# A change to a kernel

A Trainium2 kernel in Tile. Each change is traced through the code before it is run; then its result is given, and at the end why.

## The inputs

From the reference program:

~~~python
kernel_name = 'mk_gnn_preln_d1_gnn_r8_0cdbfd'
_drawn_inputs = setup_inputs
def setup_inputs(seed: int=0):
    np.random.seed(seed)
    _w = jnp.asarray
    def _rec_inputs():
        import jax
        import jax.numpy as jnp
        _gk = jax.random.key(seed)
        x = -0.0008691 + 1 * jax.random.normal(jax.random.fold_in(_gk, 1), (6250, 128), jnp.float32)
        _s = jax.random.randint(jax.random.fold_in(_gk, 2), (100000,), 0, 6250, jnp.int32)
        _d = jax.random.randint(jax.random.fold_in(_gk, 3), (100000,), 0, 6250, jnp.int32)
        _loop = jnp.arange(6250, dtype=jnp.int32)
        src = jnp.concatenate([_s, _d, _loop])
        dst = jnp.concatenate([_d, _s, _loop])
        _o = jnp.argsort(dst, stable=True)
        src = src[_o]
        dst = dst[_o]
        return (x, src, dst)
    x, src, dst = _rec_inputs()
    def _L0_gnn_setup():
        import jax, jax.numpy as jnp
        import numpy as np
        N_NODES = 1250
        N_EDGES = 80000
        IN_CH = 128
        OUT_CH = 128
        key = jax.random.key(seed)
        k1, k2, k3, k4 = jax.random.split(key, 4)
        x = jax.random.normal(k1, (N_NODES, IN_CH), dtype=jnp.float32)
        edge_index = jax.random.randint(k2, (2, N_EDGES), 0, N_NODES, dtype=jnp.int64)
        bound = 1.0 / np.sqrt(2 * IN_CH)
        W = jax.random.uniform(k3, (OUT_CH, 2 * IN_CH), dtype=jnp.float32, minval=-bound, maxval=bound)
        b = jax.random.uniform(k4, (OUT_CH,), dtype=jnp.float32, minval=-bound, maxval=bound)
        return {'x': x, 'W': W, 'b': b, 'edge_index': edge_index}
    _L0_gnn_all = _L0_gnn_setup()
    _L0_gnn_in = {k: v for k, v in _L0_gnn_all.items() if k in ('W', 'b')}
    del _L0_gnn_all
    return {'x': x, 'src': src, 'dst': dst, 'L0_gnn_W': _L0_gnn_in['W'], 'L0_gnn_b': _L0_gnn_in['b']}
def setup_inputs(seed=0):
    import zlib
    import numpy as np
    out = dict(_drawn_inputs(seed))
    spreads = {}
    factors = {}
    for name, (base, spread) in spreads.items():
        noise = np.random.default_rng([zlib.crc32(name.encode()), seed]).standard_normal(out[name].shape)
        drawn = base * np.exp(spread * noise) if base else spread * noise
        out[name] = jnp.asarray(drawn.astype(out[name].dtype))
    for name, factor in factors.items():
        out[name] = (out[name] * factor).astype(out[name].dtype)
    return out
~~~

## The kernel

This version passes the check below. Parts that the changes do not touch are left out, as marked.

~~~python
import math
from contextlib import ExitStack
import concourse.bass as bass
import concourse.tile as tile
from concourse import mybir
from concourse.masks import make_identity
F32 = mybir.dt.float32
F32R = mybir.dt.float32r
F16 = mybir.dt.float16
BF16 = mybir.dt.bfloat16
I32 = mybir.dt.int32
I16 = mybir.dt.int16
# ... lines 13 to 16 left out
P = 128
FMAX = float.fromhex("0x1.fffffep+127")
FMAXR = float.fromhex("0x1.ffep+127")
VMAX = 1.0e30
WMAX = 1.0e30
EPS = 1e-5
MAGIC = 12582912.0
L = 125
LD = 49
WIN = 1792
# ... lines 27 to 36 stand in the diff
TL = 10
UL = 6
MID = 62
SQ = 64
WN = 14
PB = 12
DB = PB + 13
def divisor_near(n, target, most):
    return min((d for d in range(1, most + 1) if n % d == 0), key=lambda d: abs(d - target))
def gnn_kernel(tc, x, src, dst, W, b, out):
    nc = tc.nc
    N, C = x.shape
    E = src.shape[0]
    Q = N // L
# ... lines 51 to 65 stand in the diff
    T_ = nc.tensor
    S_ = nc.sync
    NPAD = P * LD
    def at(ap, offset, pattern):
        return bass.AP(tensor=ap.tensor, offset=ap.offset + offset, ap=pattern)
    def gather(o, table, idx):
        G_.indirect_dma_start(out=o, out_offset=None, in_=table,
                              in_offset=bass.IndirectOffsetOnAxis(ap=idx, axis=0))
    def iota(o, pattern, base, mult):
        G_.iota(o, pattern=pattern, base=base, channel_multiplier=mult, allow_small_or_imprecise_dtypes=True)
    with ExitStack() as ctx:
        const = ctx.enter_context(tc.tile_pool(name="const", bufs=1))
        dram = ctx.enter_context(tc.tile_pool(name="dram", bufs=1, space=DRAM))
# ... lines 79 to 81 left out
        M = dram.tile([P * (GR + 2), C], F32, name="M")
        M_v = M.rearrange("(k p) c -> p k c", p=P)
        bad = const.tile([1, 1], I32, name="bad")
        ident = const.tile([P, P], F32, name="ident")
# ... lines 86 to 88 left out
        with ExitStack() as body:
            body.enter_context(tc.manual_schedule())
            keep = body.enter_context(tc.tile_pool(name="keep", bufs=1))
            identb = keep.tile([P, P], BF16, name="identb")
# ... lines 93 to 95 left out
            X = keep.tile([P, Q * C], F32, name="X")
# ... lines 97 to 100 left out
            TQ, TD, TV = (T3[:, i] for i in range(3))
            Vb = [keep.tile([P, 512], F16, name=f"Vb{i}") for i in range(2)]
            zero = keep.tile([P, 512], BF16, name="zero")
            ridx = keep.tile([P, GR], I32, name="ridx")
            slim = keep.tile([P, GR], F32, name="slim")
            lane_dl = keep.tile([P, NS], I32, name="lane_dl")
            badc = keep.tile([P, 32], F32, name="badc")
            ones = keep.tile([P, P], F32, name="ones")
            nbias = keep.tile([P, LD + 1], F32, name="nbias")
            ends = keep.tile([P, LD + 1], F32, name="ends")
# ... lines 111 to 114 left out
            over_ = keep.tile([P, 1], F32, name="over_")
            mend_i = keep.tile([P, 1], I32, name="mend_i")
            mend = keep.tile([P, C], F32, name="mend")
            none = keep.tile([P, C], F32, name="none")
            state = {"gathered": 0, "ran": 0, "prev": None}
            def ring(i):
                s = i % GB * U * C
                return X[:, s:s + U * C].rearrange("p (u c) -> p u c", c=C)
# ... lines 123 to 129 stand in the diff
                k = state["ran"]
                state["ran"] = k + 1
                i, j = divmod(k, U)
                G = ring(i)
                if state["prev"] is not None:
                    V.scalar_tensor_tensor(G[:, j], state["prev"], slim[:, k:k + 1], G[:, j],
                                           op0=ALU.min, op1=ALU.max)
                state["prev"] = G[:, j]
# ... lines 138 to 145 stand in the diff
                ps_t = pre.enter_context(tc.tile_pool(name="ps_t", bufs=2, space=PSUM))
                ps_m = pre.enter_context(tc.tile_pool(name="ps_m", bufs=2, space=PSUM))
                dup_ = ps_d.tile([P, 2048], F32, name="dup")
                dup = dup_[:, :WIN]
                idle = dup_[:, WIN:]
                win0 = T3.rearrange("p t b s -> p (t b s)").bitcast(I32)[:, :2 * HWIN]
                for c0 in (0, HWIN):
                    e = S_ if c0 == 0 else A_
                    for p0, p1, o in ((1, 113, STEP - HWIN), (113, P - 1, 113 * STEP - HWIN), (0, 1, 0),
                                      (P - 1, P, E - 2 * HWIN)):
                        e.dma_start(win0[p0:p1, c0:c0 + HWIN], at(dst, o + c0, [[STEP, p1 - p0], [1, HWIN]]))
# ... lines 157 to 161 left out
                xs = X[:L].rearrange("l (q c) -> l q c", c=C)
                def load_x(q0):
                    for e, (p0, p1) in zip((S_, S_), PARTS):
                        e.dma_start(xs[p0:p1, q0:q0 + GQ], x_l[p0:p1, q0:q0 + GQ])
                load_x(0)
                S_.dma_start(w_sb, W)
                for r in (0, 32):
                    S_.dma_start(bsrc[r:r + 1], at(b, 0, [[C, 1], [1, C]]))
# ... lines 170 to 173 left out
                G_.affine_select(out=startc, in_=startc, compare_op=ALU.not_equal, fill=float(HWIN), base=0,
                                 pattern=[[1, 1]], channel_multiplier=1)
                G_.affine_select(out=startc, in_=startc, compare_op=ALU.not_equal, fill=float(E - HWIN), base=1 - P,
                                 pattern=[[1, 1]], channel_multiplier=1)
# ... lines 178 to 185 left out
                G_.affine_select(out=wrow, in_=wrow, compare_op=ALU.is_ge, fill=-2.0, base=SQ - 1,
                                 pattern=[[0, L + 1]], channel_multiplier=-1)
                G_.memset(wmask, 0.0)
                for step_, base in ((1, 0), (1, SQ)):
                    G_.affine_select(out=wmask, in_=wmask, compare_op=ALU.not_equal, fill=1.0, base=base,
                                     pattern=[[step_, Q]], channel_multiplier=-1)
# ... lines 192 to 207 left out
                KA = pool.tile([P, 64 + WIN], I16, name="KA")
                KB = pool.tile([P, 64 + WIN], I16, name="KB")
                dlc_ = pool.tile([P, 64 + WIN + 2], BF16, name="dlc_")
                dlc = dlc_[:, 64:64 + WIN]
                V.memset(badc, 0.0)
# ... lines 213 to 224 left out
                for v in Vb:
                    V.memset(v, 0.0)
                    V.memset(v[32:64], 1.0)
                def make_sel(q0, q1):
                    V.tensor_tensor(Sel[:, q0:q1],
                                    wmask[:, q0:q1].rearrange("k (q o) -> k q o", o=1).to_broadcast([P, q1 - q0, L + 1]),
                                    wrow.rearrange("k (o m) -> k o m", o=1).to_broadcast([P, q1 - q0, L + 1]), ALU.mult)
                make_sel(0, 30)
# ... lines 233 to 238 stand in the diff
                junk = [t[:, 64:].bitcast(BF16) for t in (KA, KB)]
                for i in range(2):
                    A_.activation(junk[i][:, :HWIN], win0[:, i * HWIN:i * HWIN + HWIN], AF.Sign, scale=2.0, bias=nthr2,
                                  accum_out=sums[:, i:i + 1])
                A_.activation(mrow16[:, 0], mrow[:, 0], AF.Square, bias=half)
                A_.activation(mrow[:, 1], mrow[:, 0], AF.Square, scale=2.0, bias=half)
                V.scalar_tensor_tensor(begin, sums[:, 0:1], -0.5, startc, op0=ALU.mult, op1=ALU.add)
                V.scalar_tensor_tensor(begin, sums[:, 1:2], -0.5, begin, op0=ALU.mult, op1=ALU.add)
                V.tensor_scalar_min(begin, begin, float(E - WIN))
                V.tensor_copy(begin_i, begin)
                swin = pool.tile([P, WIN + 8], I32, name="swin")
                pk = pool.tile([P, OV + WIN], I32, name="pk")
                dwin = pk[:, OV:]
                big_ = pool.tile([P, OV + WIN], F32, name="big")
                big = big_[:, :WIN]
                gather(swin[:, :WIN], src.rearrange("(e o) -> e o", o=1), begin_i[:, 0:1])
                gather(dwin, dst.rearrange("(e o) -> e o", o=1), begin_i[:, 0:1])
# ... lines 256 to 259 left out
                def moments(q0, q1):
                    for q in range(q0, q1):
# ... lines 262 to 282 left out
                T_.transpose(p[:, :C], w_sb[:, C:], ident)
                T_.transpose(p[:, C:2 * C], w12, ident)
                A_.copy(wT, p[:, :2 * C])
                moments(0, GQ)
                scales(0, GQ)()
                V.tensor_copy(identb, ident)
                neg = pool.tile([P, P], BF16, name="neg")
                V.tensor_scalar_mul(neg, identb, -100.0)
                negb = pool.tile([P, P], BF16, name="negb")
                V.tensor_scalar_mul(negb, identb, -1.0)
                for r in range(2):
                    S_.dma_start(Bp[L:L + 1, r].bitcast(F32), at(frow, r * C, [list(frow.ap[0]), [0, Q], [1, C]]))
                S_.dma_start(M_v[:, 0], none)
                V.tensor_copy(IQ, row[:, 0, :Q].rearrange("p (q o) -> p q o", o=1).to_broadcast([P, Q, NBLK]))
                V.tensor_copy(IL, row[:, 1, :LD].rearrange("p (q o) -> p q o", o=1).to_broadcast([P, LD, NBLK]))
                for i in range(NBLK):
                    V.tensor_scalar_add(IW[:, :, i], row[:, 1, :WN], float(near[i]))
                V.tensor_scalar(nbias, row[:, 0], -2.0, -1.0, op0=ALU.mult, op1=ALU.add)
                for j, w_ in enumerate((swin, dwin)):
                    S_.dma_start(SC[j:j + 1], w_[:1, :1])
                for q0 in range(GQ, Q, GQ):
                    load_x(q0)
                kk = pool.tile([P, NS], F32, name="kk")
# ... lines 306 to 313 stand in the diff
                pos_h = pool.tile([P, 1], F32, name="pos_h")
                obias = pool.tile([P, 1], F32, name="obias")
                G_.memset(pos_h, 0.5)
                G_.memset(obias, -100.5)
                cnt_x = pool.tile([P, 1], F32, name="cnt_x")
                dpad = pool.tile([P, 1], F32, name="dpad")
                body_m = pool.tile([P, 1], F32, name="body_m")
                for t_, all_, last in ((cnt_x, 2 * LD - WIN, 2 * (LASTD + 1) - WIN), (dpad, LD + 1, LD + 2), (body_m, 1, 0)):
                    G_.memset(t_, float(all_))
                    G_.affine_select(out=t_, in_=t_, compare_op=ALU.not_equal, fill=float(last), base=1 - P,
                                     pattern=[[1, 1]], channel_multiplier=1)
                S_.dma_start(at(Bt, N * C, [[C, NPAD - N], [1, C]]), zero[:NPAD - N, :2 * C].bitcast(F32))
                fl = pool.tile([P, 2 * NBLK], F32, name="fl")
                fin_ = big[:, :2 * C]
                def finite(t, n_, m_, c):
                    for v, op, o in ((VMAX, ALU.is_lt, badc[:m_, c:c + 1]), (-VMAX, ALU.is_gt, badc[:m_, c + 1:c + 2])):
                        V.tensor_scalar(fin_[:m_, :n_], t, v, None, op0=op, op1=ALU.add, accum_out=o)
                        V.tensor_scalar(o, o, -1.0, float(n_), op0=ALU.mult, op1=ALU.add)
                def found():
                    V.tensor_tensor(fl[:, :1], sums[:, :1], sums[:, 1:], ALU.add)
                    V.tensor_tensor(fl[:, :1], fl[:, :1], fl[:, :1], ALU.mult)
                    V.tensor_scalar(fl[:, :1], fl[:, :1], float((2 * HWIN - 1) ** 2), None, op0=ALU.is_ge)
                    V.scalar_tensor_tensor(badc[:, 8:9], lane, 1.0, fl[:, :1], op0=ALU.is_ge, op1=ALU.mult)
# ... lines 337 to 341 left out
                def apart():
                    V.tensor_copy(bs[:, :P], spread.pop("p")[:1, :P])
                    V.tensor_tensor(bs[:, P:2 * P - 1], bs[:, 1:P], bs[:, :P - 1], ALU.subtract)
                    V.tensor_scalar(bs[:, 2 * P:3 * P - 1], bs[:, P:2 * P - 1], float(WIN), None, op0=ALU.is_ge, op1=ALU.add,
                                    accum_out=badc[:1, 9:10])
# ... lines 347 to 353 left out
                NP_ = Q // 2
                steps = [dict() for _ in range(NP_)]
                stage = acc[:L, :4 * GQ * C].rearrange("l (g q c) -> l g q c", g=4, c=C)
# ... lines 357 to 360 left out
                def turn(k):
                    pt = ps_t.tile([P, 2, P], F32, name="pt")
                    for j in range(2):
                        T_.transpose(pt[:, j, :L], hs[k % 2][:, j], ident[:L, :L])
                    A_.copy(hT[k % 2][:, :, :L], pt[:, :, :L])
                def where(k):
                    g, o = divmod(2 * k, GQ)
                    return g % 2, o
                def product(k):
                    pm = steps[k]["pm"] = ps_m.tile([P, 2, 2 * C], F32, name="pm")
                    T_.matmul(pm[:L], bsel, brow.rearrange("k (o c) -> k o c", o=1).to_broadcast([P, 2, 2 * C]),
                              start=True, stop=False)
                    for j in range(2):
                        T_.matmul(pm[:L, j], hT[k % 2][:, j, :L], wT, start=False, stop=j == 1)
                    if k + 1 < NP_:
                        scaled(k + 1)
                    g, o = where(k)
                    A_.copy(Bp[:L, 0, 2 * k:2 * k + 2], pm[:L, :, :C])
                    A_.copy(stage[:, g, o:o + 2], pm[:L, :, :C])
                def add_x(q0):
                    G_.dma_start(out=XA_l[:, q0:q0 + GQ], in_=x_l[:, q0:q0 + GQ], accum_op=ALU.add)
                def remainder(k):
                    pm = steps[k].pop("pm")
                    g, o = where(k)
                    T_.matmul(pm[:L, :, :C], negI[:L, :L], Bp[:L, 0, 2 * k:2 * k + 2], start=False, stop=True,
# ... lines 386 to 400 stand in the diff
                scaled(0)
                ln(2)
                vm = pool.tile([P, WIN], BF16, name="vm")
                q16 = pool.tile([P, WIN], BF16, name="q16")
                q2 = eq[2].bitcast(I16)
                d16 = pool.tile([P, WIN], I16, name="d16")
                s16 = pool.tile([P, WIN], I16, name="s16")
                sq = swin[:, :WIN]
                A_.activation(big, sq, AF.Identity, scale=1.0 / Q, bias=kbias)
                A_.activation(s16, sq, AF.Identity, bias=nthr)
                V.tensor_scalar(d16, dwin, nthr, None, op0=ALU.add)
                V.tensor_scalar(dlc, d16, 0.0, float(LD + 1), op0=ALU.max, op1=ALU.min)
                dlc64 = eq[0].bitcast(I16)
                lq = eq[1].bitcast(I16)
                V.tensor_scalar(dlc64, dlc, 64.0, None, op0=ALU.mult)
                V.tensor_scalar(vm, big, MAGIC, -(MAGIC + L), op0=ALU.add, op1=ALU.add)
                V.tensor_scalar(lq, vm, float(-Q), None, op0=ALU.mult)
                V.tensor_tensor(q2, s16, lq, ALU.add)
                V.tensor_tensor(KA[:, 64:], dlc64, q2, ALU.add)
                ln(2)
                A_.activation(big, sq, AF.Copy, scale=float(1 << PB))
                ln(2)
                V.tensor_copy(dlc_[:, 64 + WIN:64 + WIN + 1], dpad)
                V.tensor_scalar(q16, q2, nthr, float(-Q * L), op0=ALU.subtract, op1=ALU.add)
                ticks = {"n": 0}
                def keep_on(n, first=False):
                    for i in range(n):
                        T_.matmul(idle, identb, zero[:, :256], start=first and i == 0, stop=True, skip_group_check=True)
# ... lines 429 to 456 left out
                def far():
                    e = count(identb, last=True)
                    V.tensor_tensor(e, dlc, dlc_[:, 64 - SH - 1:64 - SH - 1 + WIN], ALU.is_equal)
                    flush(1)
                def outside(v):
                    e = count(neg)
                    V.tensor_scalar(e, dlc, v, None, op0=ALU.is_equal)
                    flush(1)
                def mine():
                    V.tensor_tensor(own, dlc, s16, ALU.is_equal)
                    def mm():
                        for c0 in range(0, WIN, 512):
                            c1 = min(c0 + 512, WIN)
                            T_.matmul(dup[:, c0:c1], neg, own[:, c0:c1], start=False, stop=False)
                    queue.append(mm)
                    flush(1)
                among = {i: [] for i in range(SH + 1)}
                among[5] += [lambda: A_.copy(KB[:, 64:], KA[:, 63:63 + WIN])]
                among[10] += [mine]
                among[12] += [lambda: outside(0.0), lambda: outside(float(LD + 1))]
                among[15] += [lambda: V.scalar_tensor_tensor(dwin, dlc, float(1 << DB), big, op0=ALU.mult, op1=ALU.add)]
                among[4] += [sel_rows]
                later = {}
                for q0, at_ in ((GQ, (1, 2, 3, 5)), (2 * GQ, (8, 10, 11, 13)), (3 * GQ, (17, 19, 20, 22)),
                                (4 * GQ, (26, 28, 29, 31))):
                    among[at_[0]].append(lambda a=q0: moments(a, a + GQ // 2))
# ... lines 483 to 489 stand in the diff
                    for f in among[i]:
                        f()
# ... lines 492 to 501 stand in the diff
                less = junk[0]
                for i in range(2):
# ... lines 504 to 536 stand in the diff
                    s = 1 << i
                    parts = ((0, OV + WIN - s),)
# ... lines 539 to 550 stand in the diff
                    for j in range(NBLK):
                        T_.matmul(pt[:, :, j], s[:, j * P:(j + 1) * P], identb[:, h0:h1], start=True, stop=True)
                    A_.copy(t[:, h0:h1], pt)
                own_n = pool.tile([P, 4], F32, name="own_n")
                def own_last(j):
                    c0, c1 = j * 512, min(j * 512 + 512, WIN)
                    n = c1 - c0
                    p = ps_m.tile([P, 512], F32, name="pm")
                    T_.matmul(p[:, :n], identb, dlc[:, c0:c1], start=True, stop=False)
                    T_.matmul(p[:, :n], negb, dlc_[:, 65 + c0:65 + c1], start=False, stop=False)
# ... lines 561 to 605 stand in the diff
                make_sel(40, Q)
                for r in range(2):
                    S_.dma_start(Sel[KROW + r:KROW + r + 1],
                                 at(mrow16, r * (L + 1), [list(mrow16.ap[0]), [0, Q], [1, L + 1]]))
                tick(8)
                spread_begin()
                finite(w_sb, 2 * C, P, 18)
                finite(bsrc[:1], C, 1, 20)
# ... lines 614 to 621 stand in the diff
                dl_b = dlc.rearrange("p (b s) -> p b s", s=P)
                V.tensor_tensor(fl[:, :NBLK], dl_b[:, :, 0], IW[:, 0], ALU.is_lt)
                V.tensor_scalar_min(fl[:, NBLK:], dl_b[:, :, P - 1], float(LD))
                V.tensor_tensor(fl[:, NBLK:], fl[:, NBLK:], IW[:, WN - 1], ALU.is_gt)
                V.tensor_reduce(badc[:, 7:8], fl, axis=mybir.AxisListType.X, op=ALU.add)
                V.tensor_tensor(badc[:, 7:8], badc[:, 7:8], body_m, ALU.mult)
                for v, op, o in ((VMAX, ALU.is_lt, badc[:L, 16:17]), (-VMAX, ALU.is_gt, badc[:L, 17:18])):
                    V.tensor_scalar(fin_[:L, :Q], mv[:, :, 1], v, None, op0=op, op1=ALU.add, accum_out=o)
                    V.tensor_scalar(o, o, -1.0, float(Q), op0=ALU.mult, op1=ALU.add)
# ... lines 631 to 633 left out
                V.tensor_copy(sdl_f, sdl[:, :1])
                V.tensor_scalar(mask[:, :GR], sdl, sdl_f, None, op0=ALU.is_equal, op1=ALU.add, accum_out=heads[:, :1])
                V.scalar_tensor_tensor(heads[:, 1:], heads[:, :1], float(P), lane, op0=ALU.mult, op1=ALU.add)
                p = ps_m.tile([P, 512], F32, name="pm")
                T_.matmul(p[:P - 1, :1], ident[:, 1:], heads[:, 1:], start=True, stop=True)
                V.tensor_scalar(badc[:, 5:6], heads[:, :1], float(MENDK), None, op0=ALU.is_gt)
                V.memset(mend_i, 0)
                V.tensor_copy(mend_i[:P - 1], p[:P - 1, :1])
                S_.dma_start(bb, at(b, 0, [[0, L], [1, C]]))
            with ExitStack() as main:
# ... lines 644 to 701 left out
                def square(t):
# ... lines 703 to 705 left out
                    for j in range(2):
                        src_ = pv[SQ * j:SQ * j + Q, :, j]
                        k0, k1 = SQ * j, SQ * j + Q
# ... lines 709 to 724 left out
                fill = {"most": 6}
# ... lines 726 to 765 left out
                wait, early = 3, 12
                def get_rows(limit):
                    n = 0
                    while to_get and n < limit and state["ran"] >= min(to_get[0][1] + U, GR):
                        d, k1 = to_get.pop(0)
                        gather(R[:, d], M[:(k1 + 1) * P, :], last_e[:, d:d + 1])
                        n += 1
                def more_rows(to):
                    n = 0
                    while len(between) > fill["most"]:
                        between.pop(0)()
                    while True:
                        if state["gathered"] < NG and state["ran"] > (state["gathered"] - GB + 1) * U:
                            gather_group()
                            get_rows(2)
                            if state["gathered"] == MENDK // U + GB + 2:
                                gather(mend, M[:(MENDK + 1) * P, :], mend_i[:, 0:1])
                            continue
                        if state["ran"] < min(to, GR, state["gathered"] * U):
                            if n and between:
                                between.pop(0)()
                            stream_step()
                            n += 1
                            continue
                        break
                counted = two.tile([P, max(NS // 2, 5 * LD + 1)], F32, name="counted", bufs=1)
# ... lines 792 to 807 stand in the diff
                    V.tensor_scalar(last_e, idx, lane, None, op0=ALU.add)
                def judge():
                    z = ps_z.tile([P, 512], F32, name="z")
                    T_.matmul(z[:1, :32], ones[:, :1], badc, start=True, stop=True)
                    bsum = two.tile([1, 1], F32, name="bsum", bufs=1)
                    V.tensor_reduce(bsum, z[:1, :32], axis=mybir.AxisListType.X, op=ALU.add)
                    V.tensor_copy(bad, bsum)
                more_rows(10)
                for k, (t, i) in enumerate(pairs):
# ... lines 817 to 824 left out
                    for j in range(2):
                        for e in range(2):
                            T_.matmul(ps[:, j, :n], Bp[:, e, i + j], oh[j][:, :n], start=e == 0, stop=e == 1)
                    a = acc2[:, :, :n]
                    if i == 0:
                        o = acc[:, c0:c0 + n].rearrange("c (o n) -> c o n", o=1).to_broadcast([P, 2, n])
# ... lines 831 to 833 left out
                    more_rows(GR * (k + 1 - wait) // (len(pairs) - wait - early))
# ... lines 835 to 837 left out
                    if t in (1, 2):
                        c = (t - 1) * (Q // 2) + i // 2
                        A_.activation(counted.bitcast(BF16)[:, :NS], lane_dl, AF.Sign, scale=2.0, bias=nbias[:, c:c + 1],
                                      accum_out=ends[:, c:c + 1])
# ... lines 842 to 844 left out
                        judge()
                more_rows(GR)
                get_rows(LD)
                xa = X[:, :LD * C].rearrange("p (d c) -> p d c", c=C)
                for d0, d1 in ((0, LASTD), (LASTD, LD)):
                    for p0, p1 in ((0, 112), (112, P if d0 == 0 else P - 1)):
                        S_.dma_start(xa[p0:p1, d0:d1], at(XA, (p0 * LD + d0) * C, [[LD * C, p1 - p0], [1, (d1 - d0) * C]]))
# ... lines 852 to 859 stand in the diff
                    for j in range(m):
                        T_.transpose(p[:, j], acc_v[:, d0 + j], ident)
                    r = R[:, d0:d1]
                    V.tensor_tensor(r, r, p[:, :m], ALU.max)
                    V.tensor_tensor(r[:pl], r[:pl], xa[:pl, d0:d1], ALU.add)
                    for e, p0, p1 in ((S_, 0, 112), (A_, 112, pl)):
                        e.dma_start(at(out, (p0 * LD + d0) * C, [[LD * C, p1 - p0], [1, m * C]]), r[p0:p1])
        EB = divisor_near(E, P, P)
        beyond = nc.values_load(bad[0:1, 0:1], min_val=0, max_val=1 << 24)
        with tc.If(beyond > 0):
            with tc.tile_pool(name="any", bufs=1) as pool, tc.tile_pool(name="any2", bufs=2) as work, \
# ... lines 871 to 874 left out
                for n in range(Q):
# ... lines 876 to 878 left out
                    T_.transpose(p[:, :L], t, ident[:L, :L])
                    V.tensor_copy(BT[:, n * L:(n + 1) * L], p[:, :L])
                sd = pool.tile([1, 2, EB], I32, name="sd")
                with tc.For_i(0, E // EB, 1) as i:
                    nc.sync.dma_start(sd[:, 0], src.rearrange("(i e) -> i e", e=EB)[bass.ds(i, 1), :])
                    nc.sync.dma_start(sd[:, 1], dst.rearrange("(i e) -> i e", e=EB)[bass.ds(i, 1), :])
                    for e in range(EB):
                        s, d = (nc.values_load(sd[0:1, a, e:e + 1], engines=[mybir.EngineType.DVE],
                                               min_val=0, max_val=N - 1) for a in range(2))
                        to = best[:, bass.ds(d, 1)]
# ... lines 889 to 918 left out
def kernel(**inputs):
# ... lines 920 to 924 left out
    for name in _INS:
        a = np.ascontiguousarray(inputs[name])
        arrays[f"in_{name}"] = a
        args.append(nc.dram_tensor(f"in_{name}", a.shape, mybir.dt.from_np(a.dtype), kind="ExternalInput").ap())
    args.append(nc.dram_tensor("out_x", inputs["x"].shape, F32, kind="ExternalOutput").ap())
# ... lines 930 to 933 left out
~~~

## The check

Each version is built for the chip and then run in the instruction-level simulator with its race detector on. The run must end, and the outputs must be finite and agree with the reference within bounds. A version can fail by a data race, a semaphore race, a deadlock, NaN or inf, wrong values, a read of memory that it has not written, or a refusal by the build. The simulator fills memory that was never written with NaN and refuses most reads of bytes that still belong to an earlier tile. Tile gives a tile its slot at its first write; tiles of one tag take their slots in the order in which the code first writes them, while other ready work may be reordered; a deadlock over slots is found when the kernel is built.

## Change 1, to the kernel above

~~~diff
--- before.py
+++ after.py
@@ -27,10 +27,10 @@
 NBLK = WIN // P
 HWIN = 1024
 SH = 41
-NS = 560
+NS = 556
 ST = 576
 OV = 136
-GR = 424
+GR = 420
 MENDK = 64
 U = 8
 GB = 6
@@ -51,15 +51,20 @@
     assert C == P and Q * L == N and Q <= 50 and P * LD >= N and E >= 2 * HWIN and N < 1 << DB - PB
     KROW = 50
     GQ = 10
-    NG = GR // U
-    assert GR % U == 0 and NS == GR + OV and 2 * (WIN + OV) <= 1 << PB
+    NG = -(-GR // U)
+    assert NS == GR + OV and 2 * (WIN + OV) <= 1 << PB
     STEP = round(E * LD / N)
     LASTD = N - (P - 1) * LD
     PARTS = ((0, 112), (112, L))
     deg = E / N
     near = [min(max(round((P * i + P / 2) / deg - WN / 2), 0), LD - WN) for i in range(NBLK)]
-    DPARTS = ((0, 4, 172), (4, 8, 208), (8, 12, 236), (12, 16, 264), (16, 20, 300), (20, 24, 336), (24, 28, 368), (28, 32, 400),
-              (32, LD, GR + 1))
+    OWN0 = 17
+    DPARTS = ((OWN0, 20, 206), (20, 24, 243), (24, 28, 280), (28, 32, 315), (32, 36, 353), (36, 40, 371), (40, 44, 404),
+              (44, LD, GR + 1), (0, OWN0, GR + 1))
+    EP = 6
+    EW = GB * U
+    SETS = (WIN - EW - (1 << EP)) // (2 << EP) + 1
+    assert EW + (1 << EP) <= 2 << EP and SETS <= 16 and WIN % (2 << EP) == 0
     V = nc.vector
     G_ = nc.gpsimd
     A_ = nc.scalar
@@ -123,7 +128,7 @@
             def gather_group():
                 i = state["gathered"]
                 state["gathered"] = i + 1
-                for j in range(U):
+                for j in range(min(U, GR - i * U)):
                     k = i * U + j
                     gather(ring(i)[:, j], Bt[:, :], ridx[:, k:k + 1])
             def stream_step():
@@ -138,8 +143,8 @@
                 if k == GR - 1:
                     V.tensor_tensor(mend, mend, G[:, j], ALU.max)
                     S_.dma_start(M_v[:, GR + 1], mend)
-                if j == U - 1:
-                    S_.dma_start(M_v[:, 1 + i * U:1 + i * U + U], G)
+                if j == U - 1 or k == GR - 1:
+                    S_.dma_start(M_v[:, 1 + i * U:2 + k], G[:, :j + 1])
             with ExitStack() as pre:
                 pool = pre.enter_context(tc.tile_pool(name="pre", bufs=1))
                 ps_d = pre.enter_context(tc.tile_pool(name="ps_d", bufs=1, space=PSUM))
@@ -233,6 +238,7 @@
                 warm = pool.tile([P, 1], F32, name="warm")
                 A_.activation(warm, nthr2, AF.Sign)
                 sums = pool.tile([P, 2], F32, name="sums")
+                G_.memset(mend_i, 0)
                 begin = pool.tile([P, 1], F32, name="begin")
                 begin_i = pool.tile([P, 1], I32, name="begin_i")
                 eq = [T3[:, i].rearrange("p l b -> p (l b)") for i in range(3)]
@@ -306,8 +312,18 @@
                 iota(kk, [[1, NS]], 1, 0)
                 pads = pool.tile([P, OV], F32, name="pads")
                 iota(pads, [[2, OV]], 0, 0)
-                rows = pool.tile([1, 3, P + 2], F32, name="rows")
-                G_.memset(rows, 0.0)
+                tri = pool.tile([P, P], F32, name="tri")
+                G_.affine_select(out=tri, in_=ones, compare_op=ALU.is_ge, fill=0.0, base=0, pattern=[[1, P]],
+                                 channel_multiplier=-1)
+                level = pool.tile([P, P], F32, name="level")
+                G_.memset(level, float(WIN - 2 * GR))
+                below = pool.tile([P, P], BF16, name="below")
+                G_.memset(below, 0.0)
+                G_.affine_select(out=below, in_=below, compare_op=ALU.is_ge, fill=-4194304.0, base=1, pattern=[[1, P]],
+                                 channel_multiplier=-1)
+                flow = pool.tile([P, P], F32, name="flow")
+                rlim = pool.tile([P, 1], F32, name="rlim")
+                G_.memset(rlim, float(OV))
                 first = pool.tile([P, OV], I32, name="first")
                 G_.memset(first, 0)
                 tick_ = pool.tile([P, 32], BF16, name="tick")
@@ -386,15 +402,20 @@
                               skip_group_check=True)
                     A_.copy(stage[:, 2 + g, o:o + 2], pm[:L, :, C:])
                     A_.copy(Bp[:L, 1, 2 * k:2 * k + 2], pm[:L, :, :C])
-                    if o + 2 == GQ:
-                        q0 = 2 * k + 2 - GQ
+                    q0 = 2 * k - o
+                    o0 = GQ - 4 if q0 + GQ == Q and o + 2 == GQ else 0
+                    if o + 2 == GQ or q0 + GQ == Q and o + 2 == GQ - 4:
                         for to, j in ((Bt_l, g), (XA_l, 2 + g)):
                             for p0, p1 in PARTS:
-                                S_.dma_start(to[p0:p1, q0:q0 + GQ], stage[p0:p1, j])
+                                S_.dma_start(to[p0:p1, q0 + o0:q0 + o + 2], stage[p0:p1, j, o0:o + 2])
                         if q0 + GQ < Q:
                             add_x(q0)
-                micro = [f for k in range(NP_) for f in (lambda k=k: turn(k), lambda k=k: product(k),
-                                                         lambda k=k: remainder(k))]
+                micro = [lambda: turn(0)]
+                for k in range(NP_):
+                    micro.append(lambda k=k: product(k))
+                    if k + 1 < NP_:
+                        micro.append(lambda k=k: turn(k + 1))
+                    micro.append(lambda k=k: remainder(k))
                 def ln(n):
                     for _ in range(min(n, len(micro))):
                         micro.pop(0)()
@@ -483,7 +504,7 @@
                     among[at_[1]].append(lambda a=q0: moments(a + GQ // 2, a + GQ))
                     among[at_[2]].append(lambda a=q0: later.__setitem__(a, scales(a, a + GQ)))
                     among[at_[3]].append(lambda a=q0: later[a]())
-                for i in range(1, 35):
+                for i in range(1, 41):
                     among[i].append(lambda: ln(1))
                 for i, lag in enumerate(lags):
                     shift(lag, i == 0)
@@ -492,10 +513,10 @@
                 far()
                 flush(0)
                 u = swin
-                u_mid = pool.tile([P, 1], F32, name="u_mid")
                 offs = pool.tile([P, 2], F32, name="offs")
                 listed = pool.tile([P, 2], F32, name="listed")
                 nres = pool.tile([P, 1], F32, name="nres")
+                top = pool.tile([P, 2], F32, name="top")
                 sgn = eq[0]
                 HW = WIN // 2
                 val = s16.bitcast(BF16)
@@ -504,33 +525,28 @@
                     a = i * HW
                     A_.activation(sgn[:, a:a + HW], dup[:, a:a + HW], AF.Sign, scale=-1.0, bias=pos_h,
                                   accum_out=listed[:, i:i + 1])
+                V.tensor_scalar(flow, level, listed[:, :1], listed[:, 1:], op0=ALU.subtract, op1=ALU.subtract)
                 p = ps_m.tile([P, 512], F32, name="pm")
-                for i in range(2):
-                    T_.matmul(p[:1, :P], listed[:, i:i + 1], ident, start=i == 0, stop=i == 1)
-                keep_on(6)
-                make_sel(30, 40)
-                V.scalar_tensor_tensor(val, dup, 0.0, vm, op0=ALU.is_equal, op1=ALU.mult)
-                V.tensor_scalar(rows[:, 0, :P], p[:1, :P], -0.5, 0.5 * WIN - GR, op0=ALU.mult, op1=ALU.add)
-                V.tensor_tensor_scan(rows[:, 1, 2:], rows[:, 0, :P], rows[:, 2, :P], 0.0, op0=ALU.add, op1=ALU.max)
+                T_.matmul(p[:, :P], identb, below, start=True, stop=False)
+                T_.matmul(p[:, :P], flow, tri, start=False, stop=True)
+                T_.matmul(p[:, P:P + 1], tri, flow[:, :1], start=True, stop=True)
+                V.tensor_reduce(top[:, :1], p[:, :P], axis=mybir.AxisListType.X, op=ALU.max)
+                V.scalar_tensor_tensor(top[:, 1:], p[:, P:P + 1], top[:, :1], flow[:, :1], op0=ALU.subtract,
+                                       op1=ALU.subtract)
+                V.tensor_scalar(offs[:, :1], top[:, 1:], -1.0, 0.0, op0=ALU.mult, op1=ALU.max)
                 del p
+                V.tensor_copy(u[:, :1], offs[:, :1])
+                V.tensor_tensor_scan(u[:, 1:1 + WIN], sgn[:, :WIN], ones[:, :1].to_broadcast([P, WIN]), offs[:, :1],
+                                     op0=ALU.add, op1=ALU.add)
+                V.tensor_scalar(offs[:, 1:], offs[:, :1], -1.0, 2.0 * OV, op0=ALU.mult, op1=ALU.add)
+                V.tensor_scalar(pk[:, :OV], pads, offs[:, 1:], 0.0, op0=ALU.subtract, op1=ALU.max)
                 ln(2)
                 p = ps_m.tile([P, 512], F32, name="pm")
-                T_.matmul(p[:, :1], rows[:, 1, 1:P + 1], ones[:1, :1], start=True, stop=True)
-                V.tensor_tensor(less[:, 1:], d16[:, 1:], d16[:, :WIN - 1], ALU.is_lt)
-                V.memset(less[:, :1], 0.0)
-                V.tensor_copy(over_, p[:, :1])
+                T_.matmul(p[:P - 1, :1], ident[:, 1:], offs[:, :1], start=True, stop=True)
+                V.tensor_scalar(rlim[:P - 1], p[:P - 1, :1], -0.5, float(OV), op0=ALU.mult, op1=ALU.add)
                 del p
+                V.tensor_scalar_mul(over_, offs[:, 1:], 0.5)
                 ln(6)
-                V.tensor_scalar(offs[:, :1], over_, -2.0, 2.0 * OV, op0=ALU.mult, op1=ALU.add)
-                V.tensor_scalar_mul(offs[:, 1:], over_, 2.0)
-                V.tensor_copy(u[:, :1], offs[:, :1])
-                for a in (0, HW):
-                    if a:
-                        V.tensor_copy(u_mid, u[:, HW:HW + 1])
-                    V.tensor_tensor_scan(u[:, 1 + a:1 + a + HW], sgn[:, a:a + HW], ones[:, :1].to_broadcast([P, HW]),
-                                         u_mid if a else offs[:, :1], op0=ALU.add, op1=ALU.add)
-                    if not a:
-                        V.tensor_scalar(pk[:, :OV], pads, offs[:, 1:], 0.0, op0=ALU.subtract, op1=ALU.max)
                 V.tensor_tensor(dwin, dwin, u[:, :WIN], ALU.bitwise_or)
                 mask = big_.bitcast(I32)
                 def pass_(i, done):
@@ -539,12 +555,32 @@
                     if s == 512:
                         parts = ((0, NS), (1024, min(1024 + NS, OV + WIN - s)))
                     elif s == 1024:
-                        parts = ((GR, NS), (0, GR))
+                        parts = ((0, OV), (OV, NS))
                     for a, z in parts:
                         V.tensor_scalar(mask[:, a:z], pk[:, a + s:z + s], 2 << i, None, op0=ALU.bitwise_and)
                         V.copy_predicated(pk[:, a:z], mask[:, a:z], pk[:, a + s:z + s])
-                        if a == GR:
+                        if z == OV:
                             done()
+                def early():
+                    s2 = 2 << EP
+                    blocks = pk[:, OV:].rearrange("p (m r) -> p m r", r=s2)
+                    F, FM = (swin[:, j * 16 * EW:(j + 1) * 16 * EW].rearrange("p (m w) -> p m w", w=EW) for j in range(2))
+                    V.tensor_scalar(F[:, :SETS], blocks[:, :SETS, :EW], 0, None, op0=ALU.bitwise_or)
+                    src_ = blocks[:, :SETS, s2 // 2:s2 // 2 + EW]
+                    V.tensor_scalar(FM[:, :SETS], src_, 2 << EP, None, op0=ALU.bitwise_and)
+                    V.copy_predicated(F[:, :SETS], FM[:, :SETS], src_)
+                    d = 1
+                    while d < SETS:
+                        n = len(range(0, SETS - d, 2 * d))
+                        f, m = (t.rearrange("p (a b) w -> p a b w", b=2 * d) for t in (F, FM))
+                        V.tensor_scalar(m[:, :n, 0], f[:, :n, d], 4 * d << EP, None, op0=ALU.bitwise_and)
+                        V.copy_predicated(f[:, :n, 0], m[:, :n, 0], f[:, :n, d])
+                        d *= 2
+                    V.tensor_scalar(ridx[:, :EW], F[:, 0], PB, (1 << DB - PB) - 1, op0=ALU.logical_shift_right,
+                                    op1=ALU.bitwise_and)
+                    for _ in range(GB):
+                        gather_group()
+                    V.scalar_tensor_tensor(val, dup, 0.0, vm, op0=ALU.is_equal, op1=ALU.mult)
                 def turned(s, t, h):
                     h0, h1 = h * 32, h * 32 + 32
                     pt = ps_t.tile([P, 32, NBLK], F32, name="ptb", tag="pt")
@@ -561,45 +597,47 @@
                     T_.matmul(p[:, :n], neg, own[:, c0:c1], start=False, stop=True)
                     A_.activation(junk[1][:, c0:c1], p[:, :n], AF.Sign, scale=-1.0, bias=obias, accum_out=own_n[:, j:j + 1])
                 rest = {i: [] for i in range(12)}
-                for i in range(8):
-                    rest[i].append(lambda i=i: ln(4 if i < 7 else len(micro)))
+                for i in range(5):
+                    rest[i].append(lambda i=i: ln(4 if i < 4 else len(micro)))
                 for h in range(4):
-                    rest[3 + h].append(lambda h=h: turned(q16, TQ, h))
-                    rest[4 + h].append(lambda h=h: turned(dlc, TD, h))
-                    rest[5 + h].append(lambda h=h: turned(val, TV, h))
+                    rest[4 + h].append(lambda h=h: turned(q16, TQ, h))
+                    rest[5 + h].append(lambda h=h: turned(dlc, TD, h))
+                    rest[7 + h].append(lambda h=h: turned(val, TV, h))
                 for i, j in ((6, 0), (7, 1), (8, 2), (8, 3)):
                     rest[i].append(lambda j=j: own_last(j))
-                rest[8].append(lambda: A_.activation(junk[1], less, AF.Copy, accum_out=badc[:, 0:1]))
-                for i in (7, 8, 9, 10):
+                for i in (5, 6, 7, 8, 9, 10):
                     rest[i].append(lambda: tick(8))
                 def hand_over():
-                    for p0, p1 in ((1, 113), (113, P)):
-                        S_.dma_start(first[p0:p1], pk[p0 - 1:p1 - 1, GR:GR + OV])
+                    for p0, p1 in ((0, 112), (112, P - 1)):
+                        S_.dma_start(first[p0:p1], pk[p0 + 1:p1 + 1, :OV])
+                gather(mend, M[:P, :], mend_i[:, 0:1])
                 for i in range(11):
+                    if i == EP:
+                        early()
                     pass_(i, hand_over)
                     for f in rest[i]:
                         f()
+                add_x(Q - GQ)
                 V.tensor_tensor(nres, listed[:, :1], listed[:, 1:], ALU.add)
                 V.tensor_scalar(nres, nres, -0.5, 0.5 * WIN, op0=ALU.mult, op1=ALU.add)
                 V.tensor_tensor(nres, nres, over_, ALU.add)
                 tail_ = mask[:, :NS]
                 V.tensor_scalar(tail_, kk, nres, float(63 << DB), op0=ALU.is_gt, op1=ALU.mult)
                 V.tensor_tensor(tail_, pk[:, :NS], tail_, ALU.bitwise_or)
-                part = pk[:, :GR]
+                part = pk[:, OV:NS]
                 V.tensor_scalar(lane_dl, tail_, DB, None, op0=ALU.logical_shift_right)
                 moved = u[:, :OV]
                 V.tensor_scalar(moved, kk[:, :OV], over_, None, op0=ALU.is_le)
                 V.scalar_tensor_tensor(lane_dl[:, :OV], moved, 0.0, lane_dl[:, :OV], op0=ALU.is_equal, op1=ALU.mult)
                 tick(8)
-                V.copy_predicated(part[:, :OV], moved, first)
-                V.tensor_scalar(ridx, part, PB, (1 << DB - PB) - 1, op0=ALU.logical_shift_right, op1=ALU.bitwise_and)
-                for _ in range(GB):
-                    gather_group()
-                add_x(Q - GQ)
+                V.tensor_scalar(moved, kk[:, :OV], rlim, None, op0=ALU.is_gt)
+                V.copy_predicated(part[:, GR - OV:], moved, first)
+                V.tensor_scalar(ridx[:, EW:], part[:, EW:], PB, (1 << DB - PB) - 1, op0=ALU.logical_shift_right,
+                                op1=ALU.bitwise_and)
                 sdl = u[:, OV:GR + OV]
-                V.copy_predicated(tail_[:, :OV], moved, first)
-                V.tensor_scalar(sdl, tail_[:, :GR], DB, None, op0=ALU.logical_shift_right)
-                V.scalar_tensor_tensor(sdl[:, :OV], moved, 64.0, sdl[:, :OV], op0=ALU.mult, op1=ALU.add)
+                V.copy_predicated(tail_[:, GR:], moved, first)
+                V.tensor_scalar(sdl, tail_[:, OV:], DB, None, op0=ALU.logical_shift_right)
+                V.scalar_tensor_tensor(sdl[:, GR - OV:], moved, 64.0, sdl[:, GR - OV:], op0=ALU.mult, op1=ALU.add)
                 s = slim[:, 1:]
                 V.tensor_tensor(s, sdl[:, 1:], sdl[:, :GR - 1], ALU.is_equal)
                 V.tensor_scalar(s, s, -0.5, FMAX, op0=ALU.add, op1=ALU.mult)
@@ -614,8 +652,11 @@
                 found()
                 apart()
                 V.tensor_scalar(badc[:, 2:3], nres, float(NS), None, op0=ALU.is_gt)
-                V.tensor_scalar(badc[:1, 3:4], rows[:, 1, P + 1:P + 2], 0.0, None, op0=ALU.is_gt)
-                V.tensor_scalar(badc[:, 4:5], over_, float(OV), None, op0=ALU.is_gt)
+                V.tensor_scalar(badc[:1, 3:4], offs[:1, :1], 0.0, None, op0=ALU.is_gt)
+                V.tensor_scalar(badc[:, 4:5], over_, 0.0, None, op0=ALU.is_lt)
+                V.tensor_tensor(less[:, 1:], d16[:, 1:], d16[:, :WIN - 1], ALU.is_lt)
+                V.memset(less[:, :1], 0.0)
+                A_.activation(junk[1], less, AF.Copy, accum_out=badc[:, 0:1])
                 V.tensor_tensor(own_n[:, :2], own_n[:, :2], own_n[:, 2:], ALU.add)
                 V.tensor_tensor(own_n[:, :1], own_n[:, :1], own_n[:, 1:2], ALU.add)
                 V.tensor_tensor(badc[:, 6:7], own_n[:, :1], cnt_x, ALU.not_equal)
@@ -792,16 +833,18 @@
                 def find_ends():
                     e1 = counted[:, :LD + 1]
                     w = counted[:, LD + 1:5 * LD + 1].rearrange("p (j d) -> p j d", d=LD)
-                    V.tensor_scalar(e1, ends, -0.5, 0.5 * NS, op0=ALU.mult, op1=ALU.add)
-                    for j, (d0, d1, k1) in enumerate(DPARTS[:-1]):
-                        V.tensor_scalar(badc[:, 24 + j:25 + j], e1[:, d1:d1 + 1], float(k1), None, op0=ALU.is_gt)
+                    bound = GR - 1.0 / P
+                    V.tensor_scalar(e1, ends, -0.5, 0.5 * NS + bound - OV, op0=ALU.mult, op1=ALU.add)
+                    for j, (d0, d1, k1) in enumerate(DPARTS[:-2]):
+                        V.tensor_scalar(badc[:, 24 + j:25 + j], e1[:, d1:d1 + 1], k1 + bound, None, op0=ALU.is_gt)
+                    V.tensor_scalar(badc[:, 23:24], e1[:, OWN0:OWN0 + 1], bound, None, op0=ALU.is_lt)
                     has, late, cross, idx = (w[:, j] for j in range(4))
                     lo, hi = e1[:, :LD], e1[:, 1:]
                     V.tensor_tensor(has, hi, lo, ALU.is_gt)
-                    V.tensor_scalar(late, hi, float(GR), None, op0=ALU.is_gt)
-                    V.scalar_tensor_tensor(cross, lo, float(GR), late, op0=ALU.is_lt, op1=ALU.mult)
-                    V.scalar_tensor_tensor(idx, late, -(GR - 1.0 / P), hi, op0=ALU.mult, op1=ALU.add)
-                    V.tensor_scalar(hi, idx, -1.0, GR + 1.0, op0=ALU.mult, op1=ALU.add)
+                    V.tensor_scalar(late, hi, bound, None, op0=ALU.is_gt)
+                    V.scalar_tensor_tensor(cross, lo, bound, late, op0=ALU.is_lt, op1=ALU.mult)
+                    V.scalar_tensor_tensor(idx, late, -bound, hi, op0=ALU.mult, op1=ALU.add)
+                    V.tensor_scalar(hi, idx, -1.0, bound + 1.0, op0=ALU.mult, op1=ALU.add)
                     V.tensor_tensor(hi, hi, cross, ALU.mult)
                     V.tensor_tensor(idx, idx, hi, ALU.add)
                     V.scalar_tensor_tensor(idx, idx, float(P), has, op0=ALU.mult, op1=ALU.mult)
@@ -852,8 +895,9 @@
                 mid.close()
                 ps_f = main.enter_context(tc.tile_pool(name="ps_f", bufs=4, space=PSUM))
                 acc_v = acc[:, :P * LD].rearrange("c (p d) -> c d p", d=LD)
-                FS = (0, 4, 8, 12, 16, 20, 24, 27, 31, 35, 39, 43, 46, 49)
-                for d0, d1 in zip(FS, FS[1:]):
+                FS = (0, 4, 8, 12, 15, 17, 20, 24, 27, 31, 35, 39, 43, 46, 49)
+                FS = list(zip(FS, FS[1:]))
+                for d0, d1 in FS[5:] + FS[:5]:
                     m = d1 - d0
                     pl = P if d1 <= LASTD else P - 1
                     p = ps_f.tile([P, 4, P], F32, name="pf")
~~~

### Trace

1. Hunks in order.
 - Constants: NS 560→556, GR 424→420.
 - NG is now a ceiling; DPARTS is rewritten; OWN0, EP, EW and SETS are new.
 - `gather_group` and `stream_step` get a short last group.
 - `G_.memset(mend_i, 0)` is added early.
 - `rows` goes; `tri`, `level`, `below`, `flow` and `rlim` come.
 - `remainder` stores the last `stage` group in two pieces; `micro` is reordered.
 - The `among` loop runs to 40.
 - `u_mid` goes and `top` comes. The carry is computed by matmuls in a "pm" tile. `keep_on(6)`, `make_sel(30, 40)`, the `val` line and the `less` lines leave this place.
 - The last pass has new parts; `early()` is new.
 - `rest` is retimed, `hand_over` reverses direction, and `part` becomes `pk[:, OV:NS]`.
 - The `badc` checks, `find_ends` and the order of `FS` change.

2. Constants. NG = ceil(420/8) = 53, and the last group has min(8, 420-416) = 4 gathers. SETS = (1792-48-64)//128+1 = 14. The assertion 48+64 <= 128 holds, 1792 % 128 = 0, and NS = 420+136 = 556. At k = 419, i = 52 and j = 3, so `M_v[:, 1 + i * U:2 + k]` is columns 417 to 420, four of them, matching `G[:, :j + 1]`. M has 422 groups, so this fits.

3. Does the early gather of `mend` read unwritten bytes? `gather(mend, M[:P, :], mend_i[:, 0:1])` uses index 0, row 0 of M. `S_.dma_start(M_v[:, 0], none)` writes rows 0 to 127 earlier, and the new memset fills `mend_i`. The line that writes `none` is left out. The real gather comes later, in `more_rows`.

4. `remainder`. For q0 = 40 and o = 4, o+2 = 6 = GQ-4, so o0 = 0 and columns 40:46 are stored. For o = 8, o0 = 6 and 46:50 are stored. Middle group q0 = 20, o = 8 stores 20:30. All columns are covered once.

5. `micro`. The order is t0, p0, t1, r0, p1, t2, r1. `turn(1)` needs `hs[1]`, which `scaled(1)` inside `product(0)` should make (its body is left out). Every `product(k)` is still followed by `remainder(k)` before the next product, so one "pm" slot is held by a step and one is free for `p`. The length is still 75. `among` has keys 0 to 41, so `range(1, 41)` is legal.

6. Carry matmuls. `tri` keeps 1 where q-k >= 0. Every column of `flow` is 2(n-GR), so `flow.T @ tri` gives prefix sums along q in each row. `below` puts -4194304 where q < m-1; that is 2^22, exact in bf16. `top[:, :1]` is max over q >= m-1 of S_q. Column P holds S_m, so `top[:, 1:]` is S_{m-1} minus that maximum, and `offs` is twice the carry out to lane m-1. The third matmul's `start=True` clears written-bits over the bank; the Trainium skill's PSUM page says the data stay, and nothing accumulates onto columns 0 to 127 afterwards. The `scalar_tensor_tensor` has one tensor input in PSUM, `p[:, P:P + 1]`. Legal.

7. Carry use. Rank r lands at OV + r - o, so its first o entries lie in pk[OV-o:OV]. `hand_over` sends `pk[p0 + 1:p1 + 1, :OV]` to the lane below. `rlim` = OV - o of the next lane, and `kk > rlim` chooses the last o slots of `part[:, GR - OV:]`. Lane 127 has rlim = 136 and takes none; `first` was memset to 0. Consistent. On pass 10 the part (0, 136) comes first and triggers `done()`; the part (136, 556) reads from 1160 on, so the outgoing columns are not rewritten by it.

8. `early()` at i = 6. F and FM take 2*16*48 = 1536 of `swin`'s 1800 columns; `u` was last read by the `bitwise_or` into `dwin`. The FM mask is 128, the bit of pass 6. d = 1: n = 7, mask 256, sets 1,3,..,13. d = 2: n = 3, sets 2,6,10. d = 4: n = 2, sets 4 and 12. d = 8: n = 1, set 8, mask 2048, the bit of pass 10. Sets 14 and 15 are never read. The result is `ridx[:, :48]` for GB = 6 groups. `rest[4]` empties `micro` first, so every `Bt` store is issued before the gathers. `val` is written here, before `turned(val, TV, h)` at rest[7].

9. The removed block. The old text had `keep_on(6)`, then `make_sel(30, 40)`, then the `val` line. `keep_on` writes only `idle`, so its loss carries no data. The `val` line reappears in `early()`. Where does `make_sel(30, 40)` reappear? The added lines hold no `make_sel` in the carry block, in `early`, in the `rest` lists or after the passes. The remaining printed calls are `make_sel(0, 30)` and the unchanged `make_sel(40, Q)` with Q = 50. `make_sel` writes `Sel[:, q0:q1]` only, so columns q = 0..29 and 40..49 are written and 30..39 are not.

10. Does another write cover q = 30..39? `S_.dma_start(Sel[KROW + r:KROW + r + 1], ...)` covers all Q, but only partitions 50 and 51. The other 126 partitions of those ten columns, 126 elements each over P and L+1 values, have no printed writer. `sel_rows` has its body left out; it is unchanged, and in the earlier version the 30..40 piece was made by the line now deleted, which fills exactly the gap between the two survivors. Nothing printed memsets `Sel`.

11. Is the gap read? The readers of `Sel` are in left-out lines of the main loop. The printed loop runs over `pairs` with `Bp[:, e, i + j]`, and `wmask` is patterned over all Q, so each q needs its own selection block. Blocks 30 to 39 would then be TensorE operands whose bytes were never written, filled with NaN by the simulator.

12. Remaining places. `less` now reads `d16`, with no later printed writer, and its accumulator goes to `badc[:, 0:1]` before `judge`. Indices `badc` 24 to 30 and 23 fit in 32. `FS` pieces are at most 4 wide and cover 0 to 49. The positions of `DPARTS` are used in left-out lines.

13. Weighing. The carry, the early gathers and the short group close on printed lines. The lost `make_sel(30, 40)` does not, and no schedule supplies it. The expected first failure is the read of unwritten `Sel` blocks in the main loop. Its other appearance would be the NaN this read brings, and a hidden memset would leave wrong values instead.

Verdict before the run: it reads memory that it has not written, or goes out of bounds (chance of passing: 5 in 100).

### Result

The version read memory that it had not written, or went out of bounds.

~~~text
RuntimeError: Attempt to read data for sbuf tensor Sel_76 (id: 13) accessed memory that's partially uninitialized
~~~

## Trying a fix

Steps 9 to 11 found this fault. The message names `Sel_76`, partially uninitialized: the blocks 30 to 39 that the deleted `make_sel(30, 40)` filled. A repair must write them before the `Sel[KROW + r:KROW + r + 1]` DMAs, so the surviving `make_sel(40, Q)` is widened.

~~~diff
--- before.py
+++ after.py
@@ -642,5 +642,5 @@
                 V.tensor_tensor(s, sdl[:, 1:], sdl[:, :GR - 1], ALU.is_equal)
                 V.tensor_scalar(s, s, -0.5, FMAX, op0=ALU.add, op1=ALU.mult)
-                make_sel(40, Q)
+                make_sel(30, Q)
                 for r in range(2):
                     S_.dma_start(Sel[KROW + r:KROW + r + 1],
~~~

With `make_sel(0, 30)` and `make_sel(30, Q)` every block of `Sel` has a writer, and rows `KROW` and `KROW + 1` are still overwritten by the DMAs that follow. No tile is added, and `wmask` and `wrow` were already read at this place. The remaining risk is a second fault in the main loop, such as wrong values from `DPARTS` or `find_ends`, which the stopped run could not show; the printed arithmetic there closes. Chance of passing: 87 in 100.

The patched version passed the check.

The pass confirms that one widened call supplies the missing blocks, and it bears out the forecast that no second fault was hidden; the patched version was not run on a chip. The patch cures the fault. It gives up only the earlier place of the middle call, between the carry's matmuls and the `val` line. Restoring `make_sel(30, 40)` in the carry block would be another place to mend.

## Why change 1 failed

The rule comes from `make_sel` itself: a call writes only `Sel[:, q0:q1]`, so the calls, with any other writes to `Sel`, have to cover every part of its Q = 50 blocks that is read, before that read. Before the change three calls covered all 50 blocks, end to end, and no other printed write reaches the partitions outside the two `KROW` rows. The reading instruction is not printed; likely it is a main-loop matmul operand.

The refusal comes from the simulator. By the code, the selection blocks of ten q values would, outside the two `KROW` rows, hold whatever earlier data lay in SBUF, so wrong results are to be expected from a chip (not run).

The trace in hindsight. The forecast was right, by the real cause. Steps 9 and 10 decided it, and both hold. Step 11 rested on left-out readers and step 10 on the unseen body of `sel_rows`; the message shows that a read of `Sel` did meet unwritten bytes, and the pass of a patch that adds only blocks 30 to 39 shows that these were the ones. That the reader is a TensorE operand, as step 11 has it, stays an inference. Step 3 left the writer of `none` unseen; the patched version keeps that `mend` gather and the early `mend_i` memset and passes, so no failure arises there.

To carry over. When a block is rewritten and a helper call that fills one slice of a buffer stood inside it, list every remaining call by its range and check that, with any other writes to the buffer, they still cover all that is read.
